# A change to a kernel

A Trainium2 kernel in Tile. Each change is traced through the code before it is run; then its result is given, and at the end why.

## The inputs

From the reference program:

~~~python
kernel_name = 'mk_seq_preln_d1_jaxref_r8_09df77'
_drawn_inputs = setup_inputs
def setup_inputs(seed: int=0):
    np.random.seed(seed)
    _w = jnp.asarray
    def _L0_attn_setup():
        import jax, jax.numpy as jnp
        import numpy as np
        HIDDEN = 512
        HEADS = 32
        D_K = HIDDEN // HEADS
        key = jax.random.key(seed)
        ks = jax.random.split(key, 5)
        scale = 1.0 / np.sqrt(HIDDEN)
        x = jax.random.normal(ks[0], (2, 256, HIDDEN), dtype=jnp.float32)
        w_q = jax.random.uniform(ks[1], (HIDDEN, HIDDEN), jnp.float32, -scale, scale)
        w_k = jax.random.uniform(ks[2], (HIDDEN, HIDDEN), jnp.float32, -scale, scale)
        w_v = jax.random.uniform(ks[3], (HIDDEN, HIDDEN), jnp.float32, -scale, scale)
        w_o = jax.random.uniform(ks[4], (HIDDEN, HIDDEN), jnp.float32, -scale, scale)
        return {'x': x, 'w_q': w_q, 'w_k': w_k, 'w_v': w_v, 'w_o': w_o}
    _L0_attn_in = _L0_attn_setup()
    def _L0_ffn_setup():
        import jax, jax.numpy as jnp
        import numpy as np
        import math
        SQRT7 = math.sqrt(7.0)
        EPS = 1e-05
        def int4_quant(x):
            beta = jnp.mean(jnp.abs(x), axis=-1, keepdims=True)
            x_q = jnp.clip(jnp.round(x * SQRT7 / (beta + EPS)), -8, 7)
            return x_q * (beta * SQRT7) / SQRT7
        def int8_quant(x):
            gamma = jnp.max(jnp.abs(x), axis=-1, keepdims=True)
            x_q = jnp.clip(jnp.round(x * 127.0 / (gamma + EPS)), -128, 127)
            return x_q * gamma / 127.0
        def bitlinear(x, w, scale):
            w_mean = jnp.mean(jnp.abs(w))
            w_q = jnp.clip(jnp.round(w / (w_mean + EPS)), -1.0, 1.0)
            w_eff = w_q * w_mean * scale
            return jnp.einsum('...i,oi->...o', x, w_eff)
        key = jax.random.key(seed)
        ks = jax.random.split(key, 4)
        H, I = (512, 1376)
        B, S = (2, 256)
        x = jax.random.normal(ks[0], (B, S, H), dtype=jnp.float32)
        w_gate = jax.random.uniform(ks[1], (I, H), jnp.float32, -1.0, 1.0) / np.sqrt(H)
        w_up = jax.random.uniform(ks[2], (I, H), jnp.float32, -1.0, 1.0) / np.sqrt(H)
        w_down = jax.random.uniform(ks[3], (H, I), jnp.float32, -1.0, 1.0) / np.sqrt(I)
        ones = jnp.ones((1,), jnp.float32)
        return {'x': x, 'w_gate': w_gate, 'w_up': w_up, 'w_down': w_down, 's_gate': ones, 's_up': ones, 's_down': ones}
    _L0_ffn_in = _L0_ffn_setup()
    _d = {'L0_attn_x': _L0_attn_in['x'], 'L0_attn_w_q': _L0_attn_in['w_q'], 'L0_attn_w_k': _L0_attn_in['w_k'], 'L0_attn_w_v': _L0_attn_in['w_v'], 'L0_attn_w_o': _L0_attn_in['w_o'], 'L0_ffn_w_gate': _L0_ffn_in['w_gate'], 'L0_ffn_w_up': _L0_ffn_in['w_up'], 'L0_ffn_w_down': _L0_ffn_in['w_down'], 'L0_ffn_s_gate': _L0_ffn_in['s_gate'], 'L0_ffn_s_up': _L0_ffn_in['s_up'], 'L0_ffn_s_down': _L0_ffn_in['s_down']}
    _x0 = _d['L0_attn_x']
    _d['L0_attn_x'] = jax.random.normal(jax.random.fold_in(jax.random.key(seed), 1), (2, 1024, 512), dtype=_x0.dtype)
    del _x0
    return _d
def setup_inputs(seed=0):
    import zlib
    import numpy as np
    out = dict(_drawn_inputs(seed))
    spreads = {}
    factors = {}
    for name, (base, spread) in spreads.items():
        noise = np.random.default_rng([zlib.crc32(name.encode()), seed]).standard_normal(out[name].shape)
        drawn = base * np.exp(spread * noise) if base else spread * noise
        out[name] = jnp.asarray(drawn.astype(out[name].dtype))
    for name, factor in factors.items():
        out[name] = (out[name] * factor).astype(out[name].dtype)
    return out
~~~

## The kernel

This version passes the check below.

~~~python
import math
from collections import deque
from contextlib import ExitStack
import concourse.bass as bass
import concourse.tile as tile
from concourse import mybir
from concourse._compat import with_exitstack
from concourse.masks import make_identity
F32 = mybir.dt.float32
F32R = mybir.dt.float32r
BF16 = mybir.dt.bfloat16
FP8 = mybir.dt.float8e4
I32 = mybir.dt.int32
AF = mybir.ActivationFunctionType
ALU = mybir.AluOpType
AX = mybir.AxisListType
PSUM = bass.MemoryType.PSUM
DRAM = bass.MemoryType.DRAM
P = 128
SQRT7 = math.sqrt(7.0)
EPS = 1e-5
MAGIC = 1.5 * 2.0**23
RSQRT_SEED = 0x5F3759DF
SWAP16 = list(range(16, 32)) + list(range(16))
class Fillers:
    def __init__(self):
        self.now = 0
        self.front, self.waiting, self.back = [], deque(), []
        self.done = set()
        self.scores = 0
        self.held = []
        self.kind = "o"
    @staticmethod
    def task(name, gen, after=()):
        return {"name": name, "gen": gen, "after": set(after), "wake": 0, "take": False, "kind": "", "short": False}
    def add(self, name, gen, after=(), back=False):
        (self.back if back else self.waiting).append(self.task(name, gen, after))
    def _bank(self):
        self.held = [x for x in self.held if x[1] is None or x[1] > self.now]
        kinds = [k for k, _ in self.held]
        if "o" not in kinds:
            return "o"
        return "s" if kinds.count("s") < self.scores else ""
    def _ready(self, task):
        if task["wake"] > self.now or not task["after"] <= self.done:
            return False
        return not task["take"] or self._bank()
    def _step(self, task, where):
        if task["take"]:
            task["take"] = False
            task["kind"] = self.kind = self._bank()
            self.held.append((task["kind"], None))
        try:
            what = next(task["gen"])
        except StopIteration:
            where.remove(task)
            self.done.add(task["name"])
            return 0.0
        if what[0] == "pe":
            return what[1]
        if what[0] == "gap":
            task["wake"] = self.now + what[1]
        elif what[0] == "take":
            task["take"] = True
            task["short"] = len(what) > 1
        else:
            task["short"] = False
            self.held.remove((task["kind"], None))
            self.held.append((task["kind"], self.now + 1))
        return 0.0
    def _fill(self, width):
        while self.waiting and len(self.front) < width:
            self.front.append(self.waiting.popleft())
    def run(self, budget, width=5, short=False):
        for task in list(self.back):
            if self._ready(task):
                self._step(task, self.back)
        self._fill(width)
        while budget > 0:
            task = next((t for t in self.front if self._ready(t) and t["short"] >= short), None)
            if task is None:
                break
            budget -= self._step(task, self.front)
            self._fill(width)
        self.now += 1
        return budget
    def turn(self):
        for task in list(self.back):
            if self._ready(task):
                self._step(task, self.back)
        self._fill(6)
        for task in list(self.front):
            while task in self.front and self._ready(task):
                if self._step(task, self.front):
                    break
        self.now += 1
    def ensure(self, *names):
        while not set(names) <= self.done:
            before = self.now
            self.run(1e9)
            assert self.now - before < 2 and self.now < 1e5, names
@with_exitstack
def kernel_body(
    ctx: ExitStack,
    tc: tile.TileContext,
    x: bass.AP,
    wqT: bass.AP,
    wkT: bass.AP,
    wvT: bass.AP,
    woT: bass.AP,
    wgT: bass.AP,
    wuT: bass.AP,
    wdT: bass.AP,
    s_gate: bass.AP,
    s_up: bass.AP,
    s_down: bass.AP,
    out: bass.AP,
):
    nc = tc.nc
    ctx.enter_context(tc.manual_schedule())
    B, S, H = x.shape
    I = wgT.shape[1]
    NT = S // P
    KC = H // P
    NG = H // P
    QB = 512
    NQ = S // QB
    TQ = QB // P
    FC = (I + P - 1) // P
    SCALE = 0.25
    LEAD = 2
    const = ctx.enter_context(tc.tile_pool(name="const", bufs=1))
    sb = ctx.enter_context(tc.tile_pool(name="sb", bufs=1))
    sp = ctx.enter_context(tc.tile_pool(name="sp", bufs=3))
    dram = ctx.enter_context(tc.tile_pool(name="dram", bufs=1, space=DRAM))
    ps_s = ctx.enter_context(tc.tile_pool(name="ps_s", bufs=3, space=PSUM))
    ps_a = ctx.enter_context(tc.tile_pool(name="ps_a", bufs=1, space=PSUM))
    ps_o = ctx.enter_context(tc.tile_pool(name="ps_o", bufs=1, space=PSUM))
    fill = Fillers()
    eye = sb.tile([P, 512], F32, tag="tmp", name="eye", bufs=3)[:, :P]
    make_identity(nc, eye)
    identb = const.tile([P, P], BF16, name="identb")
    nc.vector.tensor_copy(identb, eye)
    identr = const.tile([P, P], F32R, name="identr")
    nc.vector.tensor_copy(identr, eye)
    ident = identr.bitcast(F32)
    onesr = const.tile([P, P], F32R, name="onesr")
    nc.vector.memset(eye, 1.0)
    nc.vector.tensor_copy(onesr, eye)
    ones = onesr.bitcast(F32)
    lowrow = const.tile([P, 1], F32, name="lowrow")
    nc.vector.memset(lowrow, -1.0)
    for i in range(4):
        nc.vector.memset(lowrow[32 * i : 32 * i + 16, :], 0.0)
    second = const.tile([P, 1], I32, name="second")
    nc.vector.memset(second, 1)
    for i in range(4):
        nc.vector.memset(second[32 * i : 32 * i + 16, :], 0)
    negmagic = const.tile([P, 1], F32, name="negmagic")
    nc.vector.memset(negmagic, -MAGIC)
    mcols = [const.tile([P, TQ, P], F32R, name=f"mcols{k}") for k in range(2)]
    vst = [const.tile([P, 2, 4, 4, 32], F32, name=f"vst{k}") for k in range(1)]
    for m in mcols:
        nc.gpsimd.memset(m.bitcast(F32), 0.0)
    for v in vst:
        for s in range(2):
            nc.gpsimd.memset(v[:, s, :, :, 16 * (1 - s) : 16 * (1 - s) + 16], 1.0)
    s_sb = []
    wscale = [const.tile([P, 1], F32, name=f"wscale{m}") for m in range(3)]
    wg = const.tile([P, KC, I], FP8, name="wg")
    wu = const.tile([P, KC, I], FP8, name="wu")
    wd = const.tile([P, FC, H], FP8, name="wd")
    def wide(name):
        return sb.tile([P, 512], F32, tag="wide", name=name, bufs=6)
    def scores_psum(name):
        return ps_s.tile([P, 2, QB], F32, tag="s", name=name)
    def spare(name, dtype=F32, cols=512):
        if fill.kind == "s":
            return ps_s.tile([P, 2 * cols], dtype, tag="s", name=name)[:, :cols]
        return ps_o.tile([P, cols], dtype, tag="o", name=name)
    def inverse_root(dst, var, k, name):
        a = sp.tile([P, k], F32, tag="ra", name=f"ra_{name}")
        t = sp.tile([P, k], F32, tag="rt", name=f"rt_{name}")
        y = sp.tile([P, k], F32, tag="ry", name=f"ry_{name}")
        nc.vector.tensor_scalar(a, var, EPS, None, ALU.add)
        nc.vector.tensor_scalar(
            t.bitcast(I32), a.bitcast(I32), 1, None, ALU.logical_shift_right
        )
        nc.vector.tensor_scalar(
            y.bitcast(I32), t.bitcast(I32), -1, RSQRT_SEED, ALU.mult, ALU.add
        )
        for i in range(3):
            nc.vector.tensor_tensor(t, y, y, ALU.mult)
            nc.vector.scalar_tensor_tensor(t, t, -0.5, a, ALU.mult, ALU.mult)
            nc.vector.scalar_tensor_tensor(dst if i == 2 else y, t, 1.5, y, ALU.add, ALU.mult)
    xnT = {}
    def norm_inputs(b, half, fast):
        if half == 0:
            xnT[b] = sb.tile([P, KC, S], F32, tag="xnT", name=f"xnT{b}")
        tiles = range(4 * half, 4 * half + 4)
        xs = {}
        for t in tiles:
            xs[t] = wide(f"x_{b}_{t}")
            nc.sync.dma_start(xs[t], x[b, t * P : (t + 1) * P, :])
        yield ("gap", 4)
        mv = sp.tile([P, 4, 2], F32, tag="mv1", name=f"mv1_{b}_{half}")
        for i, t in enumerate(tiles):
            st = sp.tile([P, 6], F32, tag="bn", name=f"bn1_{b}_{t}")
            nc.vector.bn_stats(st, xs[t])
            nc.vector.bn_aggr(mv[:, i, :], st)
            yield ("gap", 1)
        r = sp.tile([P, 4], F32, tag="rstd1", name=f"rstd1_{b}_{half}")
        inverse_root(r, mv[:, :, 1], 4, f"1_{b}_{half}")
        yield ("gap", 0)
        for i, t in enumerate(tiles):
            xn = sb.tile([P, H], F32, tag="tmp", name=f"xn_{b}_{t}", bufs=3)
            (nc.vector if fast else nc.gpsimd).tensor_scalar(
                xn, xs[t], mv[:, i, 0:1], r[:, i : i + 1], ALU.subtract, ALU.mult
            )
            yield ("gap", 2)
            yield ("take",)
            ps = spare(f"psx_{b}_{t}")
            for c in range(KC):
                nc.tensor.transpose(ps[:, c * P : (c + 1) * P], xn[:, c * P : (c + 1) * P], ident)
            nc.scalar.copy(
                xnT[b][:, :, t * P : (t + 1) * P], ps.rearrange("p (c t) -> p c t", c=KC)
            )
            yield ("pe", 700.0)
            yield ("give",)
    qD = {
        (b, g, h): dram.tile([2, 8 * 32, QB], F32, name=f"qD_{b}_{g}_{h}")
        for b in range(B)
        for g in range(NG)
        for h in range(NQ)
    }
    kD = {(b, g): dram.tile([8 * 32, S], F32, name=f"kD_{b}_{g}") for b in range(B) for g in range(NG)}
    vD = {
        (b, g, s): dram.tile([P, NT, P], F32, name=f"vD_{b}_{g}_{s}")
        for b in range(B)
        for g in range(NG)
        for s in range(2)
    }
    wt = {}
    def proj_weights(ap, g, name):
        w = sb.tile([P, KC, P], F32, tag="w", name=name, bufs=4)
        nc.sync.dma_start(
            w, ap.rearrange("(c p) e -> p c e", p=P)[:, :, g * P : (g + 1) * P]
        )
        return w
    def project_qk(b, g, which, h):
        if which == 1 and h == 1:
            w = wt.pop((b, g))
        else:
            w = proj_weights((wqT, wkT)[which], g, f"w{'qk'[which]}_{b}_{g}_{h}")
            if which == 1:
                wt[b, g] = w
            yield ("gap", 4)
        yield ("take",)
        name = f"{'qk'[which]}_{b}_{g}_{h}"
        ps = spare(f"ps{name}")
        for c in range(KC):
            nc.tensor.matmul(
                ps, w[:, c, :], xnT[b][:, c, h * QB : (h + 1) * QB], start=(c == 0), stop=(c == KC - 1)
            )
            if c < KC - 1:
                yield ("pe", 860.0)
        hi = sb.tile([P, QB], F32R, tag="hi", name=f"hi_{name}", bufs=2)
        lo = sb.tile([P, QB], F32R, tag="lo", name=f"lo_{name}", bufs=2)
        full = sb.tile([P, QB], F32, tag="full", name=f"full_{name}", bufs=1)
        nc.scalar.copy(full, ps)
        nc.gpsimd.tensor_copy(hi, full)
        nc.gpsimd.tensor_tensor(lo, full, hi.bitcast(F32), ALU.subtract)
        yield ("pe", 860.0)
        yield ("give",)
        yield ("gap", 3)
        for l, part in enumerate((hi, lo)):
            if which == 0:
                dst = qD[b, g, h][l].rearrange("(e a d) q -> a e d q", a=2, d=16)
                for a in range(2):
                    nc.sync.dma_start(dst[a], part.bitcast(F32))
            else:
                dst = kD[b, g].rearrange("(e l d) q -> l e d q", l=2, d=16)[l]
                nc.sync.dma_start(dst[:, :, h * QB : (h + 1) * QB], part.bitcast(F32))
            yield ("gap", 1)
    def doubled(w, s, name):
        d = sb.tile([P, 2, QB], F32, tag="e", name=name, bufs=4)[:, 0, :]
        d = d.rearrange("p (c r a d) -> p c r a d", c=KC, r=4, a=2)
        src = w.rearrange("p c (r s d) -> p c r s d", s=2, d=16)[:, :, :, s, :]
        for a in range(2):
            nc.gpsimd.tensor_copy(d[:, :, :, a, :], src)
        return d.rearrange("p c r a d -> p c (r a d)")
    def first_qk(n, which, h, w):
        b, hq, g, s = steps[n]
        name = f"{'qk'[which]}1_{n}_{h}"
        ps = spare(f"ps{name}")
        for c in range(KC):
            nc.tensor.matmul(
                ps, w[:, c, :], xnT[b][:, c, h * QB : (h + 1) * QB], start=(c == 0), stop=(c == KC - 1)
            )
        if which == 0:
            qst[n] = [sb.tile([P, QB], F32R, tag="qst", name=f"qst_{n}_{l}", bufs=6) for l in range(2)]
            nc.scalar.copy(qst[n][0], ps)
            nc.vector.tensor_tensor(qst[n][1], ps, qst[n][0].bitcast(F32), ALU.subtract)
            return
        if h == 0:
            kst[n] = sb.tile([P, S], F32R, tag="kst", name=f"kst_{n}", bufs=3)
        hi = sb.tile([P, QB], F32R, tag="hi", name=f"hi_{name}", bufs=2)
        nc.scalar.copy(hi, ps)
        nc.vector.scalar_tensor_tensor(
            kst[n][:, h * QB : (h + 1) * QB], hi.bitcast(F32), lowrow, ps, ALU.mult, ALU.add
        )
    def step_k(n):
        b, _, g, s = steps[n]
        return kD[b, g].rearrange("(r s e) q -> s r e q", r=4, s=2)[s]
    def project_v(b, g, half):
        w = proj_weights(wvT, g, f"wv_{b}_{g}_{half}")
        yield ("gap", 4)
        yield ("take",)
        ps = spare(f"psv_{b}_{g}_{half}")
        for i in range(4):
            t = 4 * half + i
            for c in range(KC):
                nc.tensor.matmul(
                    ps[:, i * P : (i + 1) * P],
                    xnT[b][:, c, t * P : (t + 1) * P],
                    w[:, c, :],
                    start=(c == 0),
                    stop=(c == KC - 1),
                )
            if i < 3:
                yield ("pe", 940.0)
        v = vst[0]
        src = ps.rearrange("p (t r s d) -> p t r s d", t=4, r=4, s=2)
        for s in range(2):
            nc.scalar.copy(v[:, s, :, :, 16 * s : 16 * s + 16], src[:, :, :, s, :])
        for s in range(2):
            nc.scalar.dma_start(
                vD[b, g, s][:, 4 * half : 4 * half + 4, :],
                v[:, s].rearrange("p t r e -> p t (r e)"),
            )
        yield ("pe", 940.0)
        yield ("give",)
    steps = [
        (b, h, g, s) for b in range(B) for h in range(NQ) for g in range(NG) for s in range(2)
    ]
    kst, qst, vt = {}, {}, {}
    pm, mrow = {}, {}
    def load_k(n):
        kst[n] = sb.tile([P, S], F32R, tag="kst", name=f"kst_{n}", bufs=3)
        nc.sync.dma_start(kst[n].bitcast(F32), step_k(n))
    def load_q(n):
        b, h, g, s = steps[n]
        qst[n] = []
        for l in range(2):
            q = sb.tile([P, QB], F32R, tag="qst", name=f"qst_{n}_{l}", bufs=6)
            rows = qD[b, g, h][l].rearrange("(r s e) q -> s r e q", r=4, s=2)[s]
            nc.sync.dma_start(q.bitcast(F32), rows)
            qst[n].append(q)
    def load_v(n):
        b, h, g, s = steps[n]
        vt[n] = sb.tile([P, NT, 4, 32], F32, tag="v", name=f"v_{n}", bufs=2)
        nc.sync.dma_start(vt[n].rearrange("p t r e -> p (t r e)"), vD[b, g, s].rearrange("p t e -> p (t e)"))
    def max_scores(n, i):
        kh, t = divmod(i, TQ)
        if i == 0:
            pm[n] = sp.tile([P, TQ, 2, 4], F32, tag="pm", name=f"pm_{n}")
        ps = [scores_psum(f"psm_{n}_{i}_{j}") for j in range(2)]
        for l in range(2):
            for r in range(4):
                rows = slice(32 * r, 32 * r + 32)
                nc.tensor.matmul(
                    ps[r // 2][:, r % 2, :],
                    qst[n][l][rows, t * P : (t + 1) * P],
                    kst[n][rows, kh * QB : (kh + 1) * QB],
                    start=(l == 0),
                    stop=(l == 1),
                )
        for j in range(2):
            nc.vector.tensor_reduce(
                pm[n][:, t, kh, 2 * j : 2 * j + 2], ps[j], AX.X, ALU.max, negate=True
            )
    def max_parts(n):
        m = sp.tile([P, TQ, 4], F32, tag="m", name=f"m_{n}")
        p = pm.pop(n)
        nc.vector.tensor_tensor(m, p[:, :, 0, :], p[:, :, 1, :], ALU.min)
        cols = mcols[n % 2].rearrange("p t (r c) -> p t r c", r=4)
        nc.vector.tensor_copy(cols[:, :, :, 0], m)
        nc.vector.tensor_tensor(cols[:, :, :, 1], m, cols[:, :, :, 0].bitcast(F32), ALU.subtract)
    def max_rows(n):
        yield ("take", "short")
        ps = spare(f"psn_{n}")
        for t in range(TQ):
            nc.tensor.matmul(
                ps[:, t * P : (t + 1) * P], mcols[n % 2][:, t, :], identr, start=True, stop=True
            )
        mrow[n] = sb.tile([P, QB], F32R, tag="mrow", name=f"mrow_{n}", bufs=2)
        nc.scalar.copy(mrow[n], ps)
        yield ("pe", 700.0)
        yield ("give",)
    probs = {}
    def exp_scores(n, i):
        ps = [scores_psum(f"pse_{n}_{i}_{j}") for j in range(2)]
        for l in range(3):
            for r in range(4):
                rows = slice(32 * r, 32 * r + 32)
                if l < 2:
                    left, right = kst[n][rows, i * P : (i + 1) * P], qst[n][l][rows, :]
                else:
                    rows = slice(32 * r, 32 * r + 2)
                    left, right = onesr[rows, :], mrow[n][rows, :]
                nc.tensor.matmul(
                    ps[r // 2][:, r % 2, :], left, right, start=(l == 0), stop=(l == 2)
                )
        probs[n, i] = []
        for j in range(2):
            e = sb.tile([P, 2, QB], F32, tag="e", name=f"e_{n}_{i}_{j}", bufs=4)
            nc.scalar.activation(e, ps[j], AF.Exp, scale=SCALE)
            probs[n, i].append(e)
    acc, po, OT = {}, {}, {}
    def weigh_values(n, i):
        if i == 0:
            acc[n] = ps_a.tile([P, QB], F32, tag="a", name=f"pso_{n}")
        e = probs.pop((n, i))
        for r in range(4):
            nc.tensor.matmul(
                acc[n][32 * r : 32 * r + 32, :],
                vt[n][:, i, r, :],
                e[r // 2][:, r % 2, :],
                start=(i == 0),
                stop=(i == NT - 1),
            )
        if i == NT - 1:
            po[n] = sb.tile([P, QB], F32, tag="po", name=f"po_{n}", bufs=3)
            nc.scalar.copy(po[n], acc[n])
    def normalise(n):
        b, h, g, _ = steps[n]
        p0, p1 = po.pop(n - 1), po.pop(n)
        dD = dram.tile([4, 2, QB], F32, name=f"dD_{n}")
        rD = dram.tile([4, 2, QB], F32, name=f"rD_{n}")
        yield ("gap", 3)
        for s, p in enumerate((p0, p1)):
            nc.sync.dma_start(dD[:, s, :], p[16 * (1 - s) :: 32, :])
        yield ("gap", 3)
        k = 8 * QB // P
        den = sp.tile([P, k], F32, tag="den", name=f"den_{n}", bufs=2)
        nc.sync.dma_start(den, bass.AP(dD.tensor, dD.offset, [[k, P], [1, k]]))
        yield ("gap", 4)
        nc.vector.copy_predicated(p0, second.to_broadcast([P, QB]), p1)
        nc.vector.reciprocal(den, den)
        yield ("gap", 2)
        nc.sync.dma_start(bass.AP(rD.tensor, rD.offset, [[k, P], [1, k]]), den)
        yield ("gap", 3)
        rden = sb.tile([P, QB], F32, tag="rden", name=f"rden_{n}", bufs=1)
        nc.sync.dma_start(
            rden, bass.AP(rD.tensor, rD.offset, [[QB, 8], [0, 16], [1, QB]])
        )
        yield ("gap", 4)
        OT[b, h, g] = sb.tile([P, QB], F32, tag="OT", name=f"OT_{b}_{h}_{g}", bufs=5)
        nc.gpsimd.tensor_tensor(OT[b, h, g], p0, rden, ALU.mult)
    def normalise_last(n):
        b, h, g, _ = steps[n]
        p0, p1 = po.pop(n - 1), po.pop(n)
        den = sb.tile([P, QB], F32, tag="rden", name=f"den_{n}", bufs=1)
        nc.scalar.copy(den, acc.pop(n))
        ot = sb.tile([P, QB], F32, tag="OT", name=f"OT_{b}_{h}_{g}", bufs=5)
        for i in range(TQ):
            cols = slice(i * P, (i + 1) * P)
            nc.vector.copy_predicated(den[:, cols], second.to_broadcast([P, P]), p0[:, cols])
            nc.vector.copy_predicated(p0[:, cols], second.to_broadcast([P, P]), p1[:, cols])
            nc.vector.stream_shuffle(den[:, cols], den[:, cols], SWAP16)
            nc.vector.reciprocal(den[:, cols], den[:, cols])
            nc.vector.tensor_tensor(ot[:, cols], p0[:, cols], den[:, cols], ALU.mult)
        OT[b, h, g] = ot
    wo = []
    def load_wo():
        for g in range(NG):
            t = const.tile([P, H], F32, name=f"wo{g}")
            nc.sync.dma_start(t, woT[g * P : (g + 1) * P, :])
            wo.append(t)
        yield ("gap", 1)
    mats = (
        [
            (ap, [(c, n, P, min(512, I - n)) for c in range(KC) for n in range(0, I, 512)])
            for ap in (wgT, wuT)
        ]
        + [(wdT, [(c, 0, min(P, I - c * P), H) for c in range(FC)])]
    )
    wsum, whalf = {}, {}
    def load_raw(engine, m, i, name):
        ap, parts = mats[m]
        c, n, rows, cols = parts[i]
        t = sb.tile([P, 512], F32, tag=name, name=f"{name}{m}_{c}_{n}", bufs=2)
        engine.dma_start(t[:rows, :cols], ap[c * P : c * P + rows, n : n + cols])
        return t
    def weight_sums():
        for m in range(3):
            wsum[m] = const.tile([P, 12], F32, name=f"wsum{m}")
            nc.gpsimd.memset(wsum[m], 0.0)
        todo = [(m, i) for m in range(3) for i in range(len(mats[m][1]))]
        raw = deque()
        for k in range(len(todo) + 1):
            if k < len(todo):
                raw.append(load_raw(nc.scalar, *todo[k], "raw"))
            if k >= 1:
                m, i = todo[k - 1]
                c, n, rows, cols = mats[m][1][i]
                junk = sb.tile([P, 512], BF16, tag="junk", name=f"junk{m}_{i}", bufs=1)
                nc.scalar.activation(
                    junk[:rows, :cols],
                    raw.popleft()[:rows, :cols],
                    AF.Abs,
                    accum_out=wsum[m][:rows, i : i + 1],
                )
            yield ("gap", 2)
    def weight_means():
        tot = sp.tile([P, 3], F32, tag="wtot", name="wtot")
        for m in range(3):
            nc.vector.tensor_reduce(tot[:, m : m + 1], wsum[m], AX.X, ALU.add)
        yield ("take", "short")
        ps = spare("pswm")
        nc.tensor.matmul(ps[:, 0:3], ones, tot, start=True, stop=True)
        mean = sp.tile([P, 3], F32, tag="wmean", name="wmean")
        nc.vector.tensor_scalar(mean, ps[:, 0:3], 1.0 / (I * H), None, ALU.mult)
        yield ("pe", 200.0)
        yield ("give",)
        for m in range(3):
            nc.vector.tensor_tensor(wscale[m], mean[:, m : m + 1], s_sb[m], ALU.mult)
        h = const.tile([P, 3, 2], F32, name="whalf")
        nc.vector.tensor_scalar(h[:, :, 0], mean, EPS, 0.5, ALU.add, ALU.mult)
        nc.vector.tensor_scalar(h[:, :, 1], h[:, :, 0], -1.0, None, ALU.mult)
        whalf[0] = h
    def weight_quant(m):
        h = whalf[0]
        raw = {}
        parts = mats[m][1]
        raw[0] = load_raw(nc.gpsimd, m, 0, "raws")
        yield ("gap", 2)
        for i, (c, n, rows, cols) in enumerate(parts):
            if i + 1 < len(parts):
                raw[i + 1] = load_raw(nc.gpsimd, m, i + 1, "raws")
            w = raw.pop(i)[:rows, :cols]
            low = sb.tile([P, 512], BF16, tag="low", name=f"low{m}_{i}", bufs=1)[:rows, :cols]
            high = sb.tile([P, 512], BF16, tag="high", name=f"high{m}_{i}", bufs=1)[:rows, :cols]
            nc.gpsimd.tensor_scalar(low, w, h[:rows, m, 1:2], None, ALU.is_lt)
            nc.gpsimd.tensor_scalar(high, w, h[:rows, m, 0:1], None, ALU.is_gt)
            nc.gpsimd.tensor_tensor(
                (wg, wu, wd)[m][:rows, c, n : n + cols], high, low, ALU.subtract, saturate=False
            )
            yield ("gap", 4)
    x2, stat = {}, {}
    def output_proj(b, h, tiles):
        k = f"{b}_{h}_{tiles[0]}"
        w = len(tiles)
        xr = {}
        def residual(i):
            t = h * TQ + i
            xr[i] = wide(f"xr_{b}_{t}")
            nc.sync.dma_start(xr[i], x[b, t * P : (t + 1) * P, :])
        residual(tiles[0])
        mv = sp.tile([P, TQ, 2], F32, tag="mv2", name=f"mv2_{k}", bufs=2)[:, :w, :]
        for j, i in enumerate(tiles):
            if j + 1 < w:
                residual(tiles[j + 1])
            yield ("take",)
            ps = spare(f"psy_{b}_{h}_{i}")
            for g in range(NG):
                while (b, h, g) not in OT:
                    yield ("gap", 1)
                nc.tensor.matmul(
                    ps,
                    OT[b, h, g][:, i * P : (i + 1) * P],
                    wo[g],
                    start=(g == 0),
                    stop=(g == NG - 1),
                )
                if g < NG - 1:
                    yield ("pe", 860.0)
            x2[b, h, i] = sb.tile([P, H], F32, tag="x2", name=f"x2_{b}_{h}_{i}", bufs=6)
            nc.vector.tensor_tensor(x2[b, h, i], ps, xr.pop(i), ALU.add)
            yield ("pe", 860.0)
            yield ("give",)
            st = sp.tile([P, 6], F32, tag="bn", name=f"bn2_{b}_{h}_{i}")
            nc.vector.bn_stats(st, x2[b, h, i])
            nc.vector.bn_aggr(mv[:, j, :], st)
        r, neg, dev, beta, a, c3, cg = (
            sp.tile([P, TQ], F32, tag=tag, name=f"{tag}_{k}", bufs=2)[:, :w]
            for tag in ("rstd2", "neg", "dev", "beta", "a4", "c3", "cg")
        )
        inverse_root(r, mv[:, :, 1], w, f"2_{k}")
        nc.vector.tensor_scalar(neg, mv[:, :, 0], -1.0, None, ALU.mult)
        yield ("gap", 1)
        for j, i in enumerate(tiles):
            junk = sb.tile([P, 512], BF16, tag="junk", name=f"junkx_{b}_{h}_{i}", bufs=1)
            nc.scalar.activation(
                junk, x2[b, h, i], AF.Abs, bias=neg[:, j : j + 1], accum_out=dev[:, j : j + 1]
            )
        yield ("gap", 1)
        nc.vector.scalar_tensor_tensor(beta, dev, 1.0 / H, r, ALU.mult, ALU.mult)
        nc.vector.tensor_scalar(a, beta, EPS, None, ALU.add)
        nc.vector.reciprocal(a, a)
        nc.vector.scalar_tensor_tensor(a, a, SQRT7, r, ALU.mult, ALU.mult)
        nc.vector.tensor_scalar(cg, beta, wscale[0], None, ALU.mult)
        nc.vector.tensor_tensor(cg, cg, cg, ALU.mult)
        nc.vector.scalar_tensor_tensor(c3, beta, wscale[1], cg, ALU.mult, ALU.mult)
        for j, i in enumerate(tiles):
            stat[b, h, i] = (mv[:, j, 0:1], a[:, j : j + 1], c3[:, j : j + 1])
    chunks = [(n, min(512, I - n)) for n in range(0, I, 512)]
    def ffn(b, h, i, last):
        k = f"{b}_{h}_{i}"
        t = h * TQ + i
        order = (b * NQ + h) * TQ + i
        def behind(what, by):
            while order >= by and f"{what}_{order - by}" not in fill.done:
                yield ("gap", 1)
        yield from behind("half", 2)
        mean, a, c3 = stat[b, h, i]
        xt = x2.pop((b, h, i))
        xn = sb.tile([P, H], F32, tag="tmp", name=f"xn2_{k}", bufs=3)
        if last:
            nc.vector.tensor_scalar(xn, xt, mean, a, ALU.subtract, ALU.mult)
        else:
            nc.gpsimd.tensor_scalar(xn, xt, mean, a, ALU.subtract, ALU.mult)
            yield ("gap", 2)
        nc.vector.tensor_scalar(xn, xn, -8.0, 7.0, ALU.max, ALU.min)
        xq = sb.tile([P, H], BF16, tag="xq", name=f"xq_{k}", bufs=1)
        nc.vector.tensor_scalar(xq, xn, MAGIC, -MAGIC, ALU.add, ALU.add)
        yield ("take", "short")
        ps = spare(f"psxq_{k}", BF16, 1024)
        for c in range(KC):
            nc.tensor.transpose(ps[:, c * P : (c + 1) * P], xq[:, c * P : (c + 1) * P], identb)
        xqT = sb.tile([P, KC, P], BF16, tag="xqT", name=f"xqT_{k}", bufs=2)
        nc.scalar.copy(xqT.rearrange("p c t -> p (c t)"), ps[:, : KC * P])
        yield ("pe", 300.0)
        yield ("give",)
        yield ("gap", 1)
        inter = sb.tile([P, I], F32, tag="inter", name=f"inter_{k}", bufs=2)
        g2 = {}
        def product(name, w, n, size):
            ps = spare(name)[:, :size]
            for c in range(KC):
                nc.tensor.matmul(
                    ps, xqT[:, c, :], w[:, c, n : n + size], start=(c == 0), stop=(c == KC - 1)
                )
            return ps
        def gate(j):
            n, size = chunks[j]
            yield ("take",)
            ps = product(f"pg_{k}_{n}", wg, n, size)
            g2[j] = sb.tile([P, 512], F32, tag="g2", name=f"g2_{k}_{n}", bufs=2)[:, :size]
            nc.scalar.activation(g2[j], ps, AF.Relu)
            if last:
                nc.scalar.activation(g2[j], g2[j], AF.Square)
            else:
                nc.gpsimd.tensor_tensor(g2[j], g2[j], g2[j], ALU.mult)
            yield ("pe", 900.0)
            yield ("give",)
        def up(j):
            n, size = chunks[j]
            yield ("take",)
            ps = product(f"pu_{k}_{n}", wu, n, size)
            nc.vector.tensor_tensor(inter[:, n : n + size], ps, g2.pop(j), ALU.mult)
            yield ("pe", 900.0)
            yield ("give",)
        for f, j in ((gate, 0), (gate, 1), (up, 0), (gate, 2), (up, 1), (up, 2)):
            yield from f(j)
        gm, d, f, cd = (
            sp.tile([P, 1], F32, tag=s, name=f"{s}_{k}", bufs=2) for s in ("gm", "d8", "f8", "cd")
        )
        nc.vector.tensor_reduce(gm, inter, AX.X, ALU.max, apply_absolute_value=True)
        nc.vector.tensor_scalar(gm, gm, c3, None, ALU.mult)
        nc.vector.tensor_scalar(d, gm, EPS, None, ALU.add)
        nc.vector.reciprocal(d, d)
        nc.vector.tensor_scalar(f, d, 127.0, c3, ALU.mult, ALU.mult)
        nc.vector.tensor_scalar(cd, gm, 1.0 / 127.0, wscale[2], ALU.mult, ALU.mult)
        nc.vector.tensor_scalar(inter, inter, f, MAGIC, ALU.mult, ALU.add)
        yield ("gap", 1)
        iq = sb.tile([P, I], BF16, tag="iq", name=f"iq_{k}", bufs=2)
        nc.scalar.activation(iq, inter, AF.Identity, bias=negmagic)
        fill.done.add(f"half_{order}")
        yield ("gap", 1)
        yield from behind("out", 1)
        iqT = sb.tile([P, FC, P], BF16, tag="iqT", name=f"iqT_{k}", bufs=1)
        for first, last in ((0, 8), (8, FC)):
            yield ("take", "short")
            ps = spare(f"psiq_{k}_{first}", BF16, 1024)
            for c in range(first, last):
                rows = min(P, I - c * P)
                nc.tensor.transpose(
                    ps[:rows, (c - first) * P : (c - first + 1) * P], iq[:, c * P : c * P + rows], identb
                )
            full = min(last, I // P)
            nc.scalar.copy(
                iqT[:, first:full, :].rearrange("p c t -> p (c t)"), ps[:, : (full - first) * P]
            )
            if full < last:
                rows = I - full * P
                nc.scalar.copy(iqT[:rows, full, :], ps[:rows, (full - first) * P : (last - first) * P])
            yield ("pe", 90.0 * (last - first))
            yield ("give",)
        yield ("gap", 1)
        yield ("take",)
        py = spare(f"py_{k}")
        for c in range(FC):
            rows = min(P, I - c * P)
            nc.tensor.matmul(
                py, iqT[:rows, c, :], wd[:rows, c, :], start=(c == 0), stop=(c == FC - 1)
            )
            if c in (3, 7):
                yield ("pe", 900.0)
        fill.done.add(f"out_{order}")
        y = sb.tile([P, H], F32, tag="tmp", name=f"y_{k}", bufs=3)
        nc.vector.scalar_tensor_tensor(y, py, cd, xt, ALU.mult, ALU.add)
        yield ("pe", 700.0)
        yield ("give",)
        yield ("gap", 2)
        nc.sync.dma_start(out[b, t * P : (t + 1) * P, :], y)
    def now(gen):
        for _ in gen:
            pass
    firsts = [norm_inputs(0, half, True) for half in range(2)]
    for gen in firsts:
        next(gen)
    wk1 = proj_weights(wkT, 0, "wk1")
    wq1 = proj_weights(wqT, 0, "wq1")
    for k, ap in enumerate((s_gate, s_up, s_down)):
        t = const.tile([P, 1], F32, name=f"scale{k}")
        nc.sync.dma_start(t, ap.partition_broadcast(P))
        s_sb.append(t)
    early = [project_v(0, 0, half) for half in range(2)]
    for gen in early:
        next(gen)
    w2 = {(s, k): doubled(w, s, f"w{'qk'[k]}2_{s}") for s in range(2) for k, w in ((1, wk1), (0, wq1))}
    for _ in range(5):
        next(firsts[0])
    fill.kind = "s"
    now(firsts[0])
    for _ in range(5):
        next(firsts[1])
    first_qk(0, 1, 0, w2[0, 1])
    first_qk(0, 0, 0, w2[0, 0])
    fill.kind = "o"
    def first(n, *which):
        for k, h in which:
            yield ("take",)
            first_qk(n, k, h, w2[n, k])
            yield ("pe", 3440.0)
            yield ("give",)
    def keep_keys():
        yield ("gap", 2)
        for n in range(2):
            nc.sync.dma_start(step_k(n), kst[n].bitcast(F32))
    fill.add("ln_0_1", firsts[1])
    fill.add("first_0", first(0, (1, 1)), ["ln_0_1"])
    fill.add("first_1", first(1, (1, 0), (0, 0), (1, 1)), ["first_0"])
    for half in range(2):
        fill.add(f"v_0_0_{half}", early[half], ["ln_0_1"])
    fill.add("k_0_0_1", keep_keys(), ["first_1"])
    fill.done |= {"ln_0_0", "k_0_0_0", "q_0_0_0"}
    for b in range(B):
        if b:
            need = [f"{k}_{b - 1}_{g}_{j}" for g in range(NG) for k in "qv" for j in range(2)]
            for half in range(2):
                fill.add(f"ln_{b}_{half}", norm_inputs(b, half, False), need if half == 0 else [f"ln_{b}_0"])
        have = [f"ln_{b}_{half}" for half in range(2)]
        for g in range(NG):
            if b or g:
                fill.add(f"k_{b}_{g}_0", project_qk(b, g, 1, 0), have)
                fill.add(f"k_{b}_{g}_1", project_qk(b, g, 1, 1), have + [f"k_{b}_{g}_0"])
                fill.add(f"q_{b}_{g}_0", project_qk(b, g, 0, 0), have)
                for half in range(2):
                    fill.add(f"v_{b}_{g}_{half}", project_v(b, g, half), have)
        for g in range(NG):
            fill.add(f"q_{b}_{g}_1", project_qk(b, g, 0, 1), have)
    LE = NT + LEAD
    NSTEP = len(steps)
    fill.add("sums", weight_sums(), ["first_1"], back=True)
    fill.add("wo", load_wo(), ["sums"], back=True)
    fill.add("means", weight_means(), ["sums"], back=True)
    for m in range(3):
        fill.add(f"quant{m}", weight_quant(m), [f"quant{m - 1}"] if m else ["means"], back=True)
    ffns = deque()
    for b in range(B):
        for h in range(NQ):
            last = b == B - 1 and h == NQ - 1
            ready = [f"norm_{b}_{h}_{g}" for g in range(NG - last)] + ["wo"]
            groups = ((0, 1), (2, 3)) if last else (tuple(range(TQ)),)
            for tiles in groups:
                name = f"out_{b}_{h}_{tiles[0]}"
                ffns.append((name, lambda b=b, h=h, tiles=tiles: output_proj(b, h, tiles), ready))
            for tiles in groups:
                for i in tiles:
                    prev = [f"half_{(b * NQ + h) * TQ + i - 1}"] if i and not last else []
                    ffns.append(
                        (
                            f"ffn_{b}_{h}_{i}",
                            lambda b=b, h=h, i=i, last=last: ffn(b, h, i, last),
                            prev + [f"out_{b}_{h}_{tiles[0]}", "quant0", "quant1", "quant2"],
                        )
                    )
    def feed():
        if ffns and set(ffns[0][2]) <= fill.done:
            name, gen, after = ffns.popleft()
            if name.startswith("out"):
                fill.front.insert(0, fill.task(name, gen(), after))
            else:
                fill.waiting.appendleft(fill.task(name, gen(), after))
    SHARE = 1700.0
    left = 0.0
    for T in range(LE + NT * NSTEP + 1):
        ne, ie = divmod(T - LE, NT)
        nm, im = divmod(T, NT)
        nw, iw = divmod(T - LE - 1, NT)
        fill.scores = int(T < LE - 1 or T >= NT * NSTEP)
        if (T + 5) % NT == 0 and 1 < (T + 5) // NT < NSTEP:
            n = (T + 5) // NT
            b, h, g, s = steps[n]
            fill.ensure(f"k_{b}_{g}_0", f"k_{b}_{g}_1", f"q_{b}_{g}_{h}")
            load_k(n)
            load_q(n)
        if (T - 8) % NT == 0 and 0 <= (T - 8) // NT < NSTEP:
            n = (T - 8) // NT
            b, h, g, s = steps[n]
            fill.ensure(f"v_{b}_{g}_0", f"v_{b}_{g}_1")
            load_v(n)
        if T in (TQ, NT):
            fill.ensure(f"first_{T // NT}")
        if im == 0 and 0 < nm <= NSTEP:
            max_parts(nm - 1)
            fill.front.insert(0, fill.task(f"m_{nm - 1}", max_rows(nm - 1)))
        if ie == 0 and 0 <= ne < NSTEP:
            fill.ensure(f"m_{ne}")
        if 0 <= ne < NSTEP:
            exp_scores(ne, ie)
        if 0 <= nw < NSTEP:
            weigh_values(nw, iw)
            if iw == NT - 1 and nw % 2 and nw < NSTEP - 1:
                b, h, g, _ = steps[nw]
                fill.add(f"norm_{b}_{h}_{g}", normalise(nw), back=True)
        feed()
        fill.run(100.0, short=True)
        if nm < NSTEP:
            max_scores(nm, im)
        left = fill.run(min(SHARE + left, SHARE))
    fill.scores = 3
    normalise_last(NSTEP - 1)
    while ffns or fill.front or fill.waiting or fill.back:
        while ffns and set(ffns[0][2]) <= fill.done:
            name, gen, after = ffns.popleft()
            fill.add(name, gen(), after)
        fill.turn()
def kernel(
    L0_attn_x,
    L0_attn_w_q,
    L0_attn_w_k,
    L0_attn_w_v,
    L0_attn_w_o,
    L0_ffn_w_gate,
    L0_ffn_w_up,
    L0_ffn_w_down,
    L0_ffn_s_gate,
    L0_ffn_s_up,
    L0_ffn_s_down,
):
    import numpy as np
    import concourse.bacc as bacc
    from concourse.bass_utils import run_bass_kernel_spmd
    given = {
        "x": L0_attn_x,
        "wqT": np.asarray(L0_attn_w_q).T,
        "wkT": np.asarray(L0_attn_w_k).T,
        "wvT": np.asarray(L0_attn_w_v).T,
        "woT": np.asarray(L0_attn_w_o).T,
        "wgT": np.asarray(L0_ffn_w_gate).T,
        "wuT": np.asarray(L0_ffn_w_up).T,
        "wdT": np.asarray(L0_ffn_w_down).T,
        "s_gate": L0_ffn_s_gate,
        "s_up": L0_ffn_s_up,
        "s_down": L0_ffn_s_down,
    }
    nc = bacc.Bacc("TRN2", target_bir_lowering=False, num_devices=1)
    arrays, args = {}, []
    for name, a in given.items():
        a = np.ascontiguousarray(a)
        arrays[f"in_{name}"] = a
        args.append(
            nc.dram_tensor(f"in_{name}", a.shape, mybir.dt.from_np(a.dtype), kind="ExternalInput").ap()
        )
    shape = arrays["in_x"].shape
    args.append(nc.dram_tensor("out", shape, F32, kind="ExternalOutput").ap())
    with tile.TileContext(nc) as tc:
        kernel_body(tc, *args)
    r = run_bass_kernel_spmd(nc, [arrays], core_ids=[0])
    return r.results[0]["out"]
~~~

## The check

Each version is built for the chip and then run in the instruction-level simulator with its race detector on. The run must end, and the outputs must be finite and agree with the reference within bounds. A version can fail by a data race, a semaphore race, a deadlock, NaN or inf, wrong values, a read of memory that it has not written, or a refusal by the build. The simulator fills memory that was never written with NaN and refuses most reads of bytes that still belong to an earlier tile. Tile gives a tile its slot at its first write; tiles of one tag take their slots in the order in which the code first writes them, while other ready work may be reordered; a deadlock over slots is found when the kernel is built. The race detector takes semaphore waits and drains, with what follows from them, as order. Queue order serves between TensorE's matmuls and transposes, except in the row-tile case below; on another engine it does not order a compute instruction's write after an earlier compute instruction's read, whatever the distance. It also counts as data races, when nothing orders them, two engines on one PSUM bank and 32-partition quadrant, reads included; two matmuls from different row tiles of one tiling mode into one bank and quadrant; and two Pool instructions in which different Q7 cores both read or both write the same 16 partitions, the cores being counted from each operand's start partition. A wait on an engine's compute instruction covers its earlier compute instructions. Most reads of SBUF or PSUM bytes last written under another tensor's name are refused, padding included.

## Change 1, to the kernel above

~~~diff
--- before.py
+++ after.py
@@ -225,8 +225,8 @@
             nc.scalar.copy(
                 xnT[b][:, :, t * P : (t + 1) * P], ps.rearrange("p (c t) -> p c t", c=KC)
             )
+            yield ("give",)
             yield ("pe", 700.0)
-            yield ("give",)
     qD = {
         (b, g, h): dram.tile([2, 8 * 32, QB], F32, name=f"qD_{b}_{g}_{h}")
         for b in range(B)
@@ -270,8 +270,8 @@
         nc.scalar.copy(full, ps)
         nc.gpsimd.tensor_copy(hi, full)
         nc.gpsimd.tensor_tensor(lo, full, hi.bitcast(F32), ALU.subtract)
+        yield ("give",)
         yield ("pe", 860.0)
-        yield ("give",)
         yield ("gap", 3)
         for l, part in enumerate((hi, lo)):
             if which == 0:
@@ -338,8 +338,8 @@
                 vD[b, g, s][:, 4 * half : 4 * half + 4, :],
                 v[:, s].rearrange("p t r e -> p t (r e)"),
             )
+        yield ("give",)
         yield ("pe", 940.0)
-        yield ("give",)
     steps = [
         (b, h, g, s) for b in range(B) for h in range(NQ) for g in range(NG) for s in range(2)
     ]
@@ -395,8 +395,8 @@
             )
         mrow[n] = sb.tile([P, QB], F32R, tag="mrow", name=f"mrow_{n}", bufs=2)
         nc.scalar.copy(mrow[n], ps)
+        yield ("give",)
         yield ("pe", 700.0)
-        yield ("give",)
     probs = {}
     def exp_scores(n, i):
         ps = [scores_psum(f"pse_{n}_{i}_{j}") for j in range(2)]
@@ -511,7 +511,7 @@
                     AF.Abs,
                     accum_out=wsum[m][:rows, i : i + 1],
                 )
-            yield ("gap", 2)
+            yield ("gap", 1)
     def weight_means():
         tot = sp.tile([P, 3], F32, tag="wtot", name="wtot")
         for m in range(3):
@@ -521,8 +521,8 @@
         nc.tensor.matmul(ps[:, 0:3], ones, tot, start=True, stop=True)
         mean = sp.tile([P, 3], F32, tag="wmean", name="wmean")
         nc.vector.tensor_scalar(mean, ps[:, 0:3], 1.0 / (I * H), None, ALU.mult)
+        yield ("give",)
         yield ("pe", 200.0)
-        yield ("give",)
         for m in range(3):
             nc.vector.tensor_tensor(wscale[m], mean[:, m : m + 1], s_sb[m], ALU.mult)
         h = const.tile([P, 3, 2], F32, name="whalf")
@@ -546,7 +546,7 @@
             nc.gpsimd.tensor_tensor(
                 (wg, wu, wd)[m][:rows, c, n : n + cols], high, low, ALU.subtract, saturate=False
             )
-            yield ("gap", 4)
+            yield ("gap", 2)
     x2, stat = {}, {}
     def output_proj(b, h, tiles):
         k = f"{b}_{h}_{tiles[0]}"
@@ -577,8 +577,8 @@
                     yield ("pe", 860.0)
             x2[b, h, i] = sb.tile([P, H], F32, tag="x2", name=f"x2_{b}_{h}_{i}", bufs=6)
             nc.vector.tensor_tensor(x2[b, h, i], ps, xr.pop(i), ALU.add)
+            yield ("give",)
             yield ("pe", 860.0)
-            yield ("give",)
             st = sp.tile([P, 6], F32, tag="bn", name=f"bn2_{b}_{h}_{i}")
             nc.vector.bn_stats(st, x2[b, h, i])
             nc.vector.bn_aggr(mv[:, j, :], st)
@@ -630,8 +630,8 @@
             nc.tensor.transpose(ps[:, c * P : (c + 1) * P], xq[:, c * P : (c + 1) * P], identb)
         xqT = sb.tile([P, KC, P], BF16, tag="xqT", name=f"xqT_{k}", bufs=2)
         nc.scalar.copy(xqT.rearrange("p c t -> p (c t)"), ps[:, : KC * P])
+        yield ("give",)
         yield ("pe", 300.0)
-        yield ("give",)
         yield ("gap", 1)
         inter = sb.tile([P, I], F32, tag="inter", name=f"inter_{k}", bufs=2)
         g2 = {}
@@ -652,15 +652,15 @@
                 nc.scalar.activation(g2[j], g2[j], AF.Square)
             else:
                 nc.gpsimd.tensor_tensor(g2[j], g2[j], g2[j], ALU.mult)
+            yield ("give",)
             yield ("pe", 900.0)
-            yield ("give",)
         def up(j):
             n, size = chunks[j]
             yield ("take",)
             ps = product(f"pu_{k}_{n}", wu, n, size)
             nc.vector.tensor_tensor(inter[:, n : n + size], ps, g2.pop(j), ALU.mult)
+            yield ("give",)
             yield ("pe", 900.0)
-            yield ("give",)
         for f, j in ((gate, 0), (gate, 1), (up, 0), (gate, 2), (up, 1), (up, 2)):
             yield from f(j)
         gm, d, f, cd = (
@@ -695,8 +695,8 @@
             if full < last:
                 rows = I - full * P
                 nc.scalar.copy(iqT[:rows, full, :], ps[:rows, (full - first) * P : (last - first) * P])
+            yield ("give",)
             yield ("pe", 90.0 * (last - first))
-            yield ("give",)
         yield ("gap", 1)
         yield ("take",)
         py = spare(f"py_{k}")
@@ -710,8 +710,8 @@
         fill.done.add(f"out_{order}")
         y = sb.tile([P, H], F32, tag="tmp", name=f"y_{k}", bufs=3)
         nc.vector.scalar_tensor_tensor(y, py, cd, xt, ALU.mult, ALU.add)
+        yield ("give",)
         yield ("pe", 700.0)
-        yield ("give",)
         yield ("gap", 2)
         nc.sync.dma_start(out[b, t * P : (t + 1) * P, :], y)
     def now(gen):
@@ -743,8 +743,8 @@
         for k, h in which:
             yield ("take",)
             first_qk(n, k, h, w2[n, k])
+            yield ("give",)
             yield ("pe", 3440.0)
-            yield ("give",)
     def keep_keys():
         yield ("gap", 2)
         for n in range(2):
~~~

### Trace

1. Hunks in order.
 - `norm_inputs`, `project_qk`, `project_v`, `max_rows`: `give` moves ahead of the last `pe`. This touches the accounting of PSUM tags "o" and "s".
 - `weight_sums`: gap 2 to 1 (tags raw, junk).
 - `weight_means`: `give` before `pe`.
 - `weight_quant`: gap 4 to 2 (raws, low, high).
 - `output_proj`, ffn transpose, `gate`, `up`, the iqT loop, `py`, `first`: `give` before `pe`.
 - No shape, index, semaphore or tile size changes.

2. Is a bank given back while its tile still has an unwritten reader in the code? The last readers are `nc.scalar.copy(xnT...)`, `nc.scalar.copy(full, ps)`, the two `v[...]` copies, `nc.scalar.copy(mrow[n], ps)`, `tensor_scalar(mean, ps...)`, `x2 = ps + xr`, the xqT copy, `Relu`, the `inter` multiply, the iqT copies, the `py` read, and the ends of `first_qk`. Each stands above its `give`, so a bank is given back only after every use of its tile is written.

3. Can two tasks hold one bank within a run? `give` replaces `(kind, None)` by `(kind, now + 1)`, and `_bank` keeps entries with `x[1] > self.now`. The bank therefore stays blocked until the next run, and `held.remove((task["kind"], None))` finds its entry because `take` added it.

4. Does `fill.kind` still match? `_step` sets it immediately before `next(gen)`, and `spare` is called in that same step after every `take`. The order of `give` and `pe` does not enter.

5. `short`: `give` clears it, so a 700 or 300 charge now falls in the normal run rather than the `short=True` one. `ensure(f"m_{ne}")` still drives `max_rows` to its end. Only budget changes.

6. Faster bank turnover may overfill hi/lo (`bufs=2`), which stay live until their DMAs. Take q_b_0_1 to q_b_3_1, four in a row, with two values of `now` per T.
 - A creates hi at N and charges `pe`; its `gap 3` is stepped at N+2, so wake is N+5. The hi DMA falls in the normal run N+6 and the lo DMA at N+8.
 - B takes at N+2 (two steps of 860 against 1700) and creates hi at N+4.
 - C takes at N+6 and creates hi at N+8.
 - At N+8 A stands ahead of C in `front`, so its lo DMA is written first.

 Two slots suffice, narrowly. Deficits only slow C.

7. Under `ensure`, budget 1e9 could start A, B, C on successive runs before A wakes. In such a run the old order also reached `give` within the run, so the cadence there is unchanged. The q_0_g_1 chain is first ensured at T = 59, while about 19 tasks of 3500 make 66,000 against 59 × 1700 = 100,300 of budget. The k0, k1, q order is safer, since k1 waits for k0 to finish.

8. The w tag (`bufs=4`): k0, q, v0, v1 fill it. The next k0 enters when the old k0 finishes near N+10, and q's matmuls were written by N+4, so a slot can be freed.

9. The final `turn` phase: ffn started at s runs products at s+2 to s+7 and iq at s+9; ffn 0 writes iqT at s+10 and s+11, out at s+15. ffn 1 transposes at s+15 and s+16. ffn 2 and 3 start at s+9 and write iq at s+18, so iq (`bufs=2`) keeps a margin of two turns. A task already advanced one product per turn before, since `give` and the next `take` shared a turn; the bank is merely held for less time. PSUM contention falls.

10. tmp (`bufs=3`): xn is consumed at its take, and y leaves after `gap 2`; its distance to the DMA is unchanged. For x2, c3 and a4 the older tasks keep their place in `front`.

11. raw (`bufs=2`): load k, then `Abs` of k-1; slot k-2 was read one trip earlier in the code. raws: load i+1 precedes the work on i, whose predecessor's reads are already written. Neither relies on the gap. `wo`, means and quant still follow their `after` names, so `ffn` reads filled wg, wu, wd.

12. No arithmetic, operand or wait is removed; Tile derives waits from the accesses. The riskiest place is hi/lo reuse in step 6, closed by A's earlier place in `front`. A slot deadlock at build is the residual danger, because whole-schedule timing was only sampled. The forecast is a pass.

Verdict before the run: it passes the check (chance of passing: 74 in 100).

### Result

The version deadlocked.

~~~text
DeadlockException: Deadlock detected!
Tile c3_1_1_0_12861 (needed by I-12915, InstTensorScalarPtr from kernel.py::604) is waiting for a slot of tag 'c3' of pool 'sp' (bufs=2); all of that tag's slots are held by c3_1_0_0_10608, c3_1_1_2_12835.
If the tiles on a line above must be live at the same time, raise bufs= for their tag or give some of them another tag.
  line 890, in kernel: with tile.TileContext(nc) as tc:
~~~

## Trying a fix

The message says that `c3_1_1_0` finds both slots of tag `c3` held by `c3_1_0_0` and `c3_1_1_2`. `feed` inserts each `out` task at `front` position 0, so `out_1_1_2` stands ahead of `out_1_1_0`. `ffn_1_0_3` still has to read the `c3` part of `stat` for `f`; that Vector read stands behind the Vector write of `c3_1_1_0`. The moved `give` lines likely set off the shifted order. Three groups need three slots; `mv2` and `a4` share the lifetime. The same slip threatens `g2`: with orders 8 and 9 together, gates want four tiles in two slots. A `Relu` then waits for an `up` whose product, after the early `give`, may claim that gate's bank. `raw` and `raws` are finished before any ffn, so one six-slot tag serves all three without more space.

~~~diff
--- before.py
+++ after.py
@@ -490,5 +490,5 @@
         ap, parts = mats[m]
         c, n, rows, cols = parts[i]
-        t = sb.tile([P, 512], F32, tag=name, name=f"{name}{m}_{c}_{n}", bufs=2)
+        t = sb.tile([P, 512], F32, tag="raw", name=f"{name}{m}_{c}_{n}", bufs=6)
         engine.dma_start(t[:rows, :cols], ap[c * P : c * P + rows, n : n + cols])
         return t
@@ -558,5 +558,5 @@
             nc.sync.dma_start(xr[i], x[b, t * P : (t + 1) * P, :])
         residual(tiles[0])
-        mv = sp.tile([P, TQ, 2], F32, tag="mv2", name=f"mv2_{k}", bufs=2)[:, :w, :]
+        mv = sp.tile([P, TQ, 2], F32, tag="mv2", name=f"mv2_{k}", bufs=3)[:, :w, :]
         for j, i in enumerate(tiles):
             if j + 1 < w:
@@ -584,5 +584,5 @@
             nc.vector.bn_aggr(mv[:, j, :], st)
         r, neg, dev, beta, a, c3, cg = (
-            sp.tile([P, TQ], F32, tag=tag, name=f"{tag}_{k}", bufs=2)[:, :w]
+            sp.tile([P, TQ], F32, tag=tag, name=f"{tag}_{k}", bufs=3 if tag in ("a4", "c3") else 2)[:, :w]
             for tag in ("rstd2", "neg", "dev", "beta", "a4", "c3", "cg")
         )
@@ -647,5 +647,5 @@
             yield ("take",)
             ps = product(f"pg_{k}_{n}", wg, n, size)
-            g2[j] = sb.tile([P, 512], F32, tag="g2", name=f"g2_{k}_{n}", bufs=2)[:, :size]
+            g2[j] = sb.tile([P, 512], F32, tag="raw", name=f"g2_{k}_{n}", bufs=6)[:, :size]
             nc.scalar.activation(g2[j], ps, AF.Relu)
             if last:
~~~

Three slots hold the statistics of `1_0_0`, `1_1_2` and `1_1_0` together, so the Vector write no longer waits for a later Vector read. Six raw slots cover the four gate tiles of two ffns. The small tags add 96 bytes a partition; the merge of three two-slot tags adds none. SBUF is nearly full, and a further slot wait in the final `turn` phase, on `iq` or a PSUM tag, could still show. Chance of passing: 77 in 100.

The patched version deadlocked.

~~~text
DeadlockException: Deadlock detected!
Tile cd_1_1_3_13283 (needed by I-13289, InstTensorScalarPtr from kernel.py::674) is waiting for a slot of tag 'cd' of pool 'sp' (bufs=2); all of that tag's slots are held by cd_1_1_1_13092, cd_1_1_2_13258.
Tile psiq_1_1_2_8_13313 (needed by I-13314, InstMatmult from kernel.py::688) is waiting for a slot of tag 'o' of pool 'ps_o' (bufs=1); all of that tag's slots are held by py_1_1_1_13273.
If the tiles on a line above must be live at the same time, raise bufs= for their tag or give some of them another tag.
  line 890, in kernel: with tile.TileContext(nc) as tc:
~~~

### A second try, on top of the first

The first fault is gone: no line names `c3` any more, and the build reaches the ffn tail. Another fault it hid now shows. `cd_1_1_3` wants a slot of tag `cd` while `cd_1_1_1` and `cd_1_1_2` hold both. `cd` is written at the end of the first half and last read by the `y` instruction after `py`. `ffn_1_1_3` starts on `half_9`, not on `out_9`, so it writes its `cd` while `py_1_1_1` is still unread. That write and the read in `y` are both on Vector, write first, so neither can go; the second line, `psiq_1_1_2_8` behind `py_1_1_1` on tag `o`, follows from it. `y_1_1_0` is already written, since `behind("out", 1)` puts `out_8` first. Three values are live, so `cd` alone needs three slots; `gm`, `d8` and `f8` end at once.

~~~diff
--- before.py
+++ after.py
@@ -665,5 +665,5 @@
             yield from f(j)
         gm, d, f, cd = (
-            sp.tile([P, 1], F32, tag=s, name=f"{s}_{k}", bufs=2) for s in ("gm", "d8", "f8", "cd")
+            sp.tile([P, 1], F32, tag=s, name=f"{s}_{k}", bufs=3 if s == "cd" else 2) for s in ("gm", "d8", "f8", "cd")
         )
         nc.vector.tensor_reduce(gm, inter, AX.X, ALU.max, apply_absolute_value=True)
~~~

With a third slot `cd_1_1_3` no longer waits for `y_1_1_1`, so Vector goes on, `py_1_1_1` is read and `psiq_1_1_2_8` gets its bank. `iq_1_1_3` takes the slot of `iq_1_1_1`, whose transposes stand before `py_1_1_1`, and `iqT` keeps its guard. The cost is 32 bytes a partition in a nearly full SBUF. Only the last two tiles remain behind this point, so little room is left for another slot cycle. Chance of passing: 86 in 100.

The patched version passed the check.

The pass bears out three slots for `c3` and for `cd`, though the patched version was not run on a chip. It cures both waits and gives up nothing of the change. The larger `mv2` and `a4` and the `raw` merge, with its `g2` argument, were never tested alone. "`mv2` and `a4` share the lifetime" is false: both are last read at `xn`. The orders 8 and 9, `half_9`, `out_9` and `out_8` should be 12 and 13, `half_13`, `out_13` and `out_12`.

## Why change 1 failed

A slot is freed after its tile's last reader. Where that reader stands behind the waiting write in the same in-order stream, as under `manual_schedule()`, more time cannot help: the tag can get as many slots as there are live values at that write, some of its tiles can get another tag, or the code can put the reader before the write.

For `c3` the reader is far off because `ffn` computes `f` after all six products, and `ffn_1_0_3` is popped only after `half_10`. For `cd` it lies beyond the iqT loop and `py`, while `behind("half", 2)` admits a later ffn at the end of the first half.

Before the change both tags were protected only by pace; no line tied the new writes to the old reads. Which of the moved `give` lines or shorter gaps tipped the order was not tested.

On a chip. The build stops while the instructions are being ordered, so no program exists and nothing reaches a chip.

On a chip. The build stops while the instructions are being ordered, so no program exists and nothing reaches a chip.

The trace in hindsight. Step 10 went wrong: "For x2, c3 and a4 the older tasks keep their place in `front`." The printed `feed` says otherwise: `fill.front.insert(0, fill.task(name, gen(), after))` puts an out task ahead of older ffn tasks, while an ffn goes to `waiting`. No step counted the live `c3` tiles, although `groups = ((0, 1), (2, 3)) if last` makes two for the final half, beside one from the half before.

Listing each stat's last reader would have singled out `c3`: `a4` and `mv2` are last read at the `xn` line, early in `ffn`.

Step 9 came close to the second fault. Its own timetable has ffn 1 transposing at s+15 and s+16 and ffn 3 writing iq at s+18. The `cd` of ffn 3 is written just before that iq, while the `cd` of ffn 1 stays live until its `y`, after `py`. The step counted only iq.

Step 12 named hi/lo as the riskiest reuse, which no message bears out; its remark on a residual slot deadlock was right but named no tag.

To carry over. When a change alters the pace of interleaved generator tasks under a fixed issue order, list for each small-`bufs` tag its latest reader and the number of tiles that can be live at once, and check the queue insertions and start conditions that let a newer task run ahead of that reader.
